# A change to a kernel

A Trainium2 kernel in Tile for eight cores. Each change is traced through the code before it is run; then its result is given, and at the end why.

## The kernel

This version passes the check below.

~~~python
import concourse.bass as bass
import concourse.tile as tile
from concourse import mybir
from concourse.kernels.custom_comms.mesh import tile_mesh_allgather_device
BF = mybir.dt.bfloat16
F32 = mybir.dt.float32
AF = mybir.ActivationFunctionType
ALU = mybir.AluOpType
AX = mybir.AxisListType
CORES = ("core_a", "core_b", "hbm")
T = 100
L = 722
NE = 8
def input_shard_spec():
    return {"x": (CORES, None, None), "ctx_1024": (CORES, None, None)}
def kernel(tc, ins, outs):
    nc = tc.nc
    out = outs[0]
    V, S, G, P = nc.vector, nc.scalar, nc.gpsimd, nc.tensor
    with tc.sbuf_pool(name="sb", bufs=1) as sb, tc.psum_pool(name="ps", bufs=1) as psp:
        def t(name, shape, dt=BF):
            return sb.tile(shape, dt, name=name)
        def bank(name, shape, dt=F32, tag="w", bufs=4):
            return psp.tile(shape, dt, name=name, tag=tag, bufs=bufs)
        def row2(ap):
            return ap.rearrange("(o c) -> o c", o=1)
        x_sb = t("x_sb", [T, 2, 512])
        nc.sync.dma_start(out=x_sb[:], in_=ins["x"].rearrange("b t d -> t b d"))
        NR = 12 + 4 + 64
        rows = t("rows", [NR, 128])
        S.dma_start(out=rows[0:12, :], in_=ins["L0_xattn_w_sim"].rearrange("(r c) -> r c", c=128))
        ctx_sb = []
        for b in range(2):
            c = t(f"ctx{b}", [128, 6, 512])
            nc.sync.dma_start(
                out=c[:, 0:5, :],
                in_=ins["ctx_1024"][b, 0:640, :].rearrange("(p t) d -> p t d", t=5),
            )
            nc.sync.dma_start(out=c[0:82, 5, :], in_=ins["ctx_1024"][b, 640:722, :])
            ctx_sb.append(c)
        wqv = sb.tile([128, 16, 512], BF, name="wqv", tag="big")
        for i in (0, 1, 2, 3):
            nc.sync.dma_start(
                out=wqv[:, 4 * i:4 * i + 4, :],
                in_=ins["L0_xattn_W_qv"][512 * i:512 * i + 512, :].rearrange("(k p) n -> p k n", p=128),
            )
        qw = t("qw", [128, 4, 512])
        nc.sync.dma_start(out=qw[:], in_=ins["L0_ffn_q_w"].rearrange("(k p) n -> p k n", p=128))
        kwc = t("kwc", [128, 4, 256])
        nc.sync.dma_start(out=kwc[:], in_=ins["L0_ffn_k_w"].rearrange("(k p) n -> p k n", p=128))
        vw = t("vw", [128, 4, 256])
        nc.sync.dma_start(out=vw[:], in_=ins["L0_ffn_v_w"].rearrange("(k p) n -> p k n", p=128))
        ow = t("ow", [128, 2, 512])
        nc.sync.dma_start(out=ow[:], in_=ins["L0_ffn_o_w"][0:256, :].rearrange("(k p) n -> p k n", p=128))
        w1s, w2s = [], []
        for e in range(NE):
            w1 = sb.tile([128, 4, 1024], BF, name=f"w1_{e}", tag="w1", bufs=5)
            nc.sync.dma_start(out=w1[:], in_=ins["L0_ffn_w1"][e].rearrange("(k p) n -> p k n", p=128))
            w2 = sb.tile([128, 8, 512], BF, name=f"w2_{e}", tag="w2", bufs=5)
            nc.sync.dma_start(out=w2[:], in_=ins["L0_ffn_w2"][e].rearrange("(k p) n -> p k n", p=128))
            w1s.append(w1)
            w2s.append(w2)
        ident = t("ident", [128, 128])
        identf = t("identf", [128, 128], F32)
        ones = t("ones", [128, 512])
        V.memset(ones[:], 1.0)
        V.memset(ident[:], 0.0)
        G.affine_select(out=ident[:], in_=ident[:], compare_op=ALU.not_equal, fill=1.0, base=0,
                        pattern=[[-1, 128]], channel_multiplier=1)
        V.memset(identf[:], 0.0)
        G.affine_select(out=identf[:], in_=identf[:], compare_op=ALU.not_equal, fill=1.0, base=0,
                        pattern=[[-1, 128]], channel_multiplier=1)
        mhalf = t("mhalf", [128, 2], F32)
        V.memset(mhalf[:], -0.5)
        BQ, QBO, KBO, VBO, RBO, GO, LW = 0, 512, 1024, 1536, 1792, 1800, 1804
        line = t("line", [128, LW])
        V.memset(line[:], 0.0)
        G.dma_start(out=line[0:1, GO:GO + 1], in_=row2(ins["g_xattn"]))
        G.dma_start(out=line[0:1, GO + 1:GO + 2], in_=row2(ins["g_ffn"]))
        G.dma_start(out=line[0:1, GO + 2:GO + 3], in_=row2(ins["L0_xattn_b_sim"]))
        G.dma_start(out=line[0:1, BQ:BQ + 512], in_=row2(ins["L0_xattn_b_qv"]))
        for u in range(2):
            G.dma_start(out=line[0:1, QBO:QBO + 512].rearrange("o (h u c) -> o h u c", u=2, c=16)[:, :, u, :],
                        in_=ins["L0_ffn_q_b"].rearrange("(o h c) -> o h c", o=1, c=32)[:, :, 0:16])
            G.dma_start(out=line[0:1, KBO:KBO + 512].rearrange("o (h u c) -> o h u c", u=2, c=16)[:, :, u, :],
                        in_=ins["L0_ffn_k_b"].rearrange("(o h c) -> o h c", o=1, c=16))
        G.dma_start(out=line[0:1, VBO:VBO + 256], in_=row2(ins["L0_ffn_v_b"]))
        G.dma_start(out=line[0:1, RBO:RBO + 8], in_=row2(ins["L0_ffn_router_b"]))
        rw = t("rw", [128, 4, 8])
        G.dma_start(out=rw[:], in_=ins["L0_ffn_router_w"].rearrange("(k p) n -> p k n", p=128))
        rows2 = t("rows2", [68, 128])
        G.dma_start(out=rows2[0:4, :], in_=ins["L0_ffn_o_b"].rearrange("(r c) -> r c", c=128))
        G.dma_start(out=rows2[4:68, :], in_=ins["L0_ffn_b1"].rearrange("e (r c) -> (e r) c", c=128))
        b2_sb = t("b2_sb", [8, 512])
        G.dma_start(out=b2_sb[:], in_=ins["L0_ffn_b2"][:, :])
        vaug = []
        for b in range(2):
            va = t(f"vaug{b}", [T, 16, 17])
            G.memset(va[:], 1.0)
            vaug.append(va)
        lom = t("lom", [128, 1], F32)
        pid_i = t("pid_i", [128, 1], mybir.dt.int32)
        G.iota(pid_i[:], pattern=[[0, 1]], base=0, channel_multiplier=1)
        V.tensor_scalar(out=pid_i[:], in0=pid_i[:], scalar1=4, scalar2=1, op0=ALU.logical_shift_right, op1=ALU.bitwise_and)
        V.tensor_copy(out=lom[:], in_=pid_i[:])
        V.tensor_scalar(out=lom[:], in0=lom[:], scalar1=-1.0, scalar2=None, op0=ALU.mult)
        def junk(n):
            for _ in range(n):
                pj = bank("junk", [128, 512], tag="w", bufs=4)
                P.matmul(pj[:], lhsT=ones[:, 0:128], rhs=ones[:, 0:512], start=True, stop=True)
        W2C, W3C = 4, 8
        OB, B1 = 0, 4
        cols = t("cols", [128, 12], F32)
        colsb = t("colsb", [128, 4])
        cols2 = t("cols2", [128, 68], F32)
        tg = t("tg", [128, 4], F32)
        def ln_stats(src, nm, nb):
            st = t(f"st_{nm}", [T, nb, 6], F32)
            mv = t(f"mv_{nm}", [T, nb, 2], F32)
            for b in range(nb):
                V.bn_stats(out=st[:, b, :], in_=src[b])
            for b in range(nb):
                V.bn_aggr(out=mv[:, b, :], in_=st[:, b, :])
            rs = t(f"rs_{nm}", [T, nb], F32)
            V.tensor_scalar(out=rs[:], in0=mv[:, :, 1], scalar1=1e-5, scalar2=None, op0=ALU.add)
            G.tensor_tensor(out=rs[:], in0=rs[:], in1=mhalf[0:T, 0:nb], op=ALU.pow)
            return mv, rs
        encT = t("encT", [128, 4, 2, T])
        encS = t("encS", [128, 4, 2, T])
        hqT = t("hqT", [128, 4, 2, T])
        ehqT = t("ehqT", [128, 4, 2, T])
        ehcT = t("ehcT", [128, 4, 2, T])
        hsT = t("hsT", [128, 4, 2, T])
        enc = t("enc", [T, 2, 512])
        ctxT = [t(f"ctxT{b}", [128, 4, L]) for b in range(2)]
        m2 = t("m2", [T, 2], F32)
        sims, E, En, ET = [None] * 2, [None] * 2, [None] * 2, [None] * 2
        def ctx_group(b, q):
            wdt = 256 if q < 2 else 210
            pc = bank(f"ctxp{b}_{q}", [128, 4, 256], BF)
            for tt in (2 * q, 2 * q + 1):
                n = 128 if tt < 5 else 82
                o = (tt % 2) * 128
                for k in range(4):
                    P.transpose(pc[:, k, o:o + n], ctx_sb[b][0:n, tt, k * 128:(k + 1) * 128], ident[0:n, 0:n])
            if (q + b) % 2 == 0:
                V.tensor_copy(out=ctxT[b][:, :, q * 256:q * 256 + wdt], in_=pc[:, :, 0:wdt])
            else:
                S.copy(out=ctxT[b][:, :, q * 256:q * 256 + wdt], in_=pc[:, :, 0:wdt])
        def sim_mm(b):
            sims[b] = bank(f"sim{b}", [T, 2, 512], tag="d", bufs=2)
            for h in range(2):
                for k in range(4):
                    P.matmul(sims[b][:, h, 0:361], lhsT=encS[:, k, b, :], rhs=ctxT[b][:, k, h * 361:(h + 1) * 361], start=k == 0, stop=k == 3)
        def sim_soft(b):
            nm = t(f"nm{b}", [T, 1], F32)
            V.tensor_reduce(out=nm[:], in_=sims[b][:, :, 0:361], axis=AX.XY, op=ALU.max, negate=True)
            G.tensor_scalar(out=m2[:, b:b + 1], in0=nm[:], scalar1=-1.0, scalar2=None, op0=ALU.mult)
            E[b] = t(f"E{b}", [T, L])
            rsum = t(f"rsum{b}", [T, 1], F32)
            S.activation(out=E[b][:].rearrange("p (h c) -> p h c", h=2), in_=sims[b][:, :, 0:361], func=AF.Exp, bias=nm[:], accum_out=rsum[:])
            rinv = t(f"rinv{b}", [T, 1], F32)
            V.reciprocal(out=rinv[:], in_=rsum[:])
            En[b] = t(f"En{b}", [T, L])
            V.tensor_scalar(out=En[b][:], in0=E[b][:], scalar1=rinv[:], scalar2=None, op0=ALU.mult)
        def et_mm(b):
            pe = bank(f"ETp{b}", [128, 6, T], BF)
            for tt in range(6):
                n = 128 if tt < 5 else 82
                P.transpose(pe[0:n, tt, :], En[b][:, tt * 128:tt * 128 + n], ident[0:T, 0:T])
            ET[b] = t(f"ET{b}", [128, 6, T])
            V.tensor_copy(out=ET[b][:, 0:3, :], in_=pe[:, 0:3, :])
            S.copy(out=ET[b][:, 3:5, :], in_=pe[:, 3:5, :])
            S.copy(out=ET[b][0:82, 5, :], in_=pe[0:82, 5, :])
        def hq_mm(b):
            ph = bank(f"hqp{b}", [128, 4, T])
            for k in range(4):
                for tt in range(6):
                    n = 128 if tt < 5 else 82
                    P.matmul(ph[:, k, :], lhsT=ctx_sb[b][0:n, tt, k * 128:(k + 1) * 128], rhs=ET[b][0:n, tt, :], start=tt == 0, stop=tt == 5)
            S.copy(out=hqT[:, :, b, :], in_=ph[:])
            V.tensor_tensor(out=ehqT[:, :, b, :], in0=ph[:], in1=encT[:, :, b, :], op=ALU.mult)
        ys = [None] * 2
        def y_part(b, part, kidx, start, stop):
            for k in range(4):
                P.matmul(ys[b][:], lhsT=part[:, k, b, :], rhs=wqv[:, kidx + k, :], start=False, stop=stop and k == 3)
        x2s, bases = [None] * 2, [None] * 2
        def x2_ln(b):
            x2 = t(f"x2_{b}", [T, 512], F32)
            V.scalar_tensor_tensor(out=x2[:], in0=ys[b][:], scalar=tg[0:T, 0:1], in1=x_sb[:, b, :], op0=ALU.mult, op1=ALU.add)
            mv, rs = ln_stats([x2[:]], f"y{b}", 1)
            hs = t(f"hs{b}", [T, 512])
            V.tensor_scalar(out=hs[:], in0=x2[:], scalar1=mv[:, 0, 0:1], scalar2=rs[:, 0:1], op0=ALU.subtract, op1=ALU.mult)
            x2s[b] = (x2, mv, rs)
            return hs
        def base_ops(b):
            x2, mv, rs = x2s[b]
            ab = t(f"ab{b}", [T, 2], F32)
            G.tensor_tensor(out=ab[:, 1:2], in0=rs[:], in1=tg[0:T, 1:2], op=ALU.mult)
            G.tensor_scalar(out=ab[:, 0:1], in0=ab[:, 1:2], scalar1=1.0, scalar2=None, op0=ALU.add)
            G.tensor_tensor(out=ab[:, 1:2], in0=ab[:, 1:2], in1=mv[:, 0, 0:1], op=ALU.mult)
            base = t(f"base{b}", [T, 512], F32)
            G.tensor_scalar(out=base[:], in0=x2[:], scalar1=ab[:, 0:1], scalar2=ab[:, 1:2], op0=ALU.mult, op1=ALU.subtract)
            bases[b] = base
        def hs_tr(b, hs):
            pt = bank(f"hsp{b}", [128, 4, T], BF)
            for k in range(4):
                P.transpose(pt[:, k, :], hs[:, k * 128:(k + 1) * 128], ident[0:T, 0:T])
            S.copy(out=hsT[:, 0:2, b, :], in_=pt[:, 0:2, :])
            V.tensor_copy(out=hsT[:, 2:4, b, :], in_=pt[:, 2:4, :])
        with tc.manual_schedule(engines={mybir.EngineType.PE}):
            junk(9)
            mv, rs = ln_stats([x_sb[:, 0, :], x_sb[:, 1, :]], "x", 2)
            for b in range(2):
                V.tensor_scalar(out=enc[:, b, :], in0=x_sb[:, b, :], scalar1=mv[:, b, 0:1], scalar2=rs[:, b:b + 1], op0=ALU.subtract, op1=ALU.mult)
            colp = bank("colp", [128, 12], BF)
            P.transpose(colp[:], rows[0:12, :], ident[0:12, 0:12])
            V.tensor_copy(out=cols[:], in_=colp[:])
            V.tensor_copy(out=colsb[:], in_=colp[:, 0:4])
            junk(4)
            pt = bank("encp", [128, 4, 2, T], BF)
            for b in range(2):
                for k in range(4):
                    P.transpose(pt[:, k, b, :], enc[:, b, k * 128:(k + 1) * 128], ident[0:T, 0:T])
            for k in range(4):
                if k < 2:
                    V.tensor_scalar(out=encS[:, k], in0=pt[:, k], scalar1=cols[:, W3C + k:W3C + k + 1],
                                    scalar2=cols[:, W2C + k:W2C + k + 1], op0=ALU.mult, op1=ALU.add)
                else:
                    S.activation(out=encS[:, k], in_=pt[:, k], func=AF.Identity, scale=cols[:, W3C + k:W3C + k + 1],
                                 bias=cols[:, W2C + k:W2C + k + 1])
            S.copy(out=encT[:], in_=pt[:])
            for q in range(3):
                ctx_group(0, q)
            sim_mm(0)
            sim_soft(0)
            for q in range(3):
                ctx_group(1, q)
            sim_mm(1)
            sim_soft(1)
            et_mm(0)
            colp2 = bank("colp2", [128, 68], BF)
            P.transpose(colp2[:], rows2[:], ident[0:68, 0:68])
            gp = bank("gp", [128, 3])
            P.matmul(gp[:], lhsT=ones[:, 0:128], rhs=line[:, GO:GO + 3], start=True, stop=True)
            pr = bank("rt", [T, 2])
            for b in range(2):
                for k in range(4):
                    P.matmul(pr[:, b:b + 1], lhsT=encT[:, k, b, :], rhs=colsb[:, k:k + 1], start=k == 0, stop=k == 3)
            S.activation(out=tg[:, 0:2], in_=gp[:, 0:2], func=AF.Tanh)
            V.tensor_copy(out=tg[:, 2:3], in_=gp[:, 2:3])
            V.tensor_scalar(out=tg[:, 3:4], in0=tg[:, 1:2], scalar1=0.3, scalar2=None, op0=ALU.mult)
            V.tensor_copy(out=cols2[:], in_=colp2[:])
            hq_mm(0)
            et_mm(1)
            r = t("r", [T, 2], F32)
            V.scalar_tensor_tensor(out=r[:], in0=m2[:], scalar=tg[0:T, 2:3], in1=pr[:], op0=ALU.add, op1=ALU.add)
            rb = t("rb", [T, 2, 128], F32)
            V.tensor_copy(out=rb[:], in_=r[:].unsqueeze(2).to_broadcast([T, 2, 128]))
            prow = bank("rrow", [128, 2, T])
            for b in range(2):
                P.matmul(prow[:, b, :], lhsT=rb[:, b, :], rhs=identf[0:T, 0:T], start=True, stop=True)
            nR = t("nR", [128, 2], F32)
            V.tensor_reduce(out=nR[:], in_=prow[:], axis=AX.X, op=ALU.max, negate=True)
            hq_mm(1)
            ecol = t("ecol", [T, 2])
            for b in range(2):
                S.activation(out=ecol[:, b:b + 1], in_=r[:, b:b + 1], func=AF.Exp, bias=nR[0:T, b:b + 1])
            phc = bank("hcp", [128, 2, 5])
            for b in range(2):
                for k in range(4):
                    P.matmul(phc[:, b, k:k + 1], lhsT=enc[:, b, k * 128:(k + 1) * 128], rhs=ecol[:, b:b + 1], start=True, stop=True)
                P.matmul(phc[:, b, 4:5], lhsT=ones[0:T, 0:128], rhs=ecol[:, b:b + 1], start=True, stop=True)
            rS = t("rS", [128, 2], F32)
            V.reciprocal(out=rS[:], in_=phc[:, :, 4])
            hc = t("hc", [128, 2, 4], F32)
            V.tensor_tensor(out=hc[:], in0=phc[:, :, 0:4], in1=rS[:].unsqueeze(2).to_broadcast([128, 2, 4]), op=ALU.mult)
            for b in range(2):
                V.tensor_tensor(out=ehcT[:, :, b, :], in0=encT[:, :, b, :], in1=hc[:, b, :].unsqueeze(2).to_broadcast([128, 4, T]), op=ALU.mult)
            for b in range(2):
                ys[b] = bank(f"y{b}", [T, 512], tag="d", bufs=2)
                P.matmul(ys[b][:], lhsT=ones[:, 0:T], rhs=line[:, BQ:BQ + 512], start=True, stop=False)
                y_part(b, encT, 0, True, False)
                y_part(b, hqT, 4, False, False)
                y_part(b, ehqT, 8, False, False)
                y_part(b, ehcT, 12, False, True)
            hss = [x2_ln(b) for b in range(2)]
            for b in range(2):
                base_ops(b)
            qd = t("qd", [128, 4, 16, 2, 16])
            kd = t("kd", [128, 4, 16, 2, 16])
            for u in range(2):
                G.tensor_copy(out=qd[:, :, :, u, :], in_=qw[:].rearrange("p k (h c) -> p k h c", c=32)[:, :, :, 0:16])
                G.tensor_copy(out=kd[:, :, :, u, :], in_=kwc[:].rearrange("p k (h c) -> p k h c", c=16))
            QT = t("QT", [128, 4, 2, T])
            KT = t("KT", [128, 4, 2, T])
            aoT = t("aoT", [128, 2, 2, T])
            for b in range(2):
                hs_tr(b, hss[b])
            for b in range(2):
                pq = bank(f"pq{b}", [128, 4, T])
                pk = bank(f"pk{b}", [128, 4, T])
                for tt in range(4):
                    c = slice(tt * 128, (tt + 1) * 128)
                    P.matmul(pq[:, tt], lhsT=line[:, QBO + tt * 128:QBO + (tt + 1) * 128], rhs=ones[:, 0:T], start=True, stop=False)
                    for k in range(4):
                        P.matmul(pq[:, tt], lhsT=qd[:, k, 4 * tt:4 * tt + 4].rearrange("p h u c -> p (h u c)"), rhs=hsT[:, k, b, :], start=False, stop=k == 3)
                for tt in range(4):
                    P.matmul(pk[:, tt], lhsT=line[:, KBO + tt * 128:KBO + (tt + 1) * 128], rhs=ones[:, 0:T], start=True, stop=False)
                    for k in range(4):
                        P.matmul(pk[:, tt], lhsT=kd[:, k, 4 * tt:4 * tt + 4].rearrange("p h u c -> p (h u c)"), rhs=hsT[:, k, b, :], start=False, stop=k == 3)
                qhi = t(f"qhi{b}", [128, 4, T])
                S.copy(out=qhi[:], in_=pq[:])
                V.scalar_tensor_tensor(out=QT[:, :, b, :], in0=qhi[:], scalar=lom[:], in1=pq[:], op0=ALU.mult, op1=ALU.add)
                S.copy(out=KT[:, :, b, :], in_=pk[:])
            nm16 = [t(f"nm16_{b}", [T, 4, 4]) for b in range(2)]
            def s_mm(b):
                for g in range(2):
                    psn = bank(f"S{b}{g}", [T, 2, 512], tag="d", bufs=2)
                    for a2 in range(2):
                        a = 2 * g + a2
                        for tt in range(4):
                            P.matmul(psn[:, a2, tt * T:(tt + 1) * T], lhsT=QT[32 * a:32 * a + 32, tt, b, :], rhs=KT[32 * a:32 * a + 32, tt, b, :], start=True, stop=True)
                    V.tensor_reduce(out=nm16[b][:, 2 * g:2 * g + 2, :], in_=psn[:, :, 0:400].rearrange("p a (q s) -> p a q s", q=4), axis=AX.X, op=ALU.max, negate=True)
            psts = [[None] * 4 for _ in range(2)]
            def st_mm(b):
                for a in range(4):
                    pst = bank(f"ST{b}{a}", [T, 4, T])
                    psts[b][a] = pst
                    for tt in range(4):
                        P.matmul(pst[:, tt, :], lhsT=KT[32 * a:32 * a + 32, tt, b, :], rhs=QT[32 * a:32 * a + 32, tt, b, :], start=tt == 0, stop=False, skip_group_check=True)
            EA = [[None] * 4 for _ in range(2)]
            def mx_mm(b):
                for a in range(4):
                    pst = psts[b][a]
                    for tt in range(4):
                        P.matmul(pst[:, tt, :], lhsT=nm16[b][:, a, tt:tt + 1].to_broadcast([T, T]), rhs=ident[0:T, 0:T], start=False, stop=tt == 3, skip_group_check=True)
                    EA[b][a] = t(f"EA{b}{a}", [T, 4, T])
                    S.activation(out=EA[b][a][:], in_=pst[:], func=AF.Exp, scale=0.25)
            def v_mm(b):
                pv = bank(f"pv{b}", [T, 256])
                P.matmul(pv[:], lhsT=ones[:, 0:T], rhs=line[:, VBO:VBO + 256], start=True, stop=False)
                for k in range(4):
                    P.matmul(pv[:], lhsT=hsT[:, k, b, :], rhs=vw[:, k, :], start=False, stop=k == 3)
                V.tensor_copy(out=vaug[b][:, :, 0:16], in_=pv[:].rearrange("p (h c) -> p h c", c=16))
            def av_mm(b):
                pao = bank(f"ao{b}", [T, 16, 17])
                for a in range(4):
                    for tt in range(4):
                        h = 4 * tt + a
                        P.matmul(pao[:, h, :], lhsT=EA[b][a][:, tt, :], rhs=vaug[b][:, h, :], start=True, stop=True)
                rec = t(f"rec{b}", [T, 16], F32)
                V.reciprocal(out=rec[:], in_=pao[:, :, 16])
                aon = t(f"aon{b}", [T, 256])
                V.tensor_tensor(out=aon[:].rearrange("p (h c) -> p h c", c=16), in0=pao[:, :, 0:16], in1=rec[:].unsqueeze(2).to_broadcast([T, 16, 16]), op=ALU.mult)
                return aon
            def ao_tr(b, aon):
                pa = bank(f"aoTp{b}", [128, 2, T], BF)
                for k in range(2):
                    P.transpose(pa[:, k, :], aon[:, k * 128:(k + 1) * 128], ident[0:T, 0:T])
                V.tensor_copy(out=aoT[:, :, b, :], in_=pa[:])
            s_mm(0)
            v_mm(0)
            v_mm(1)
            s_mm(1)
            st_mm(0)
            mx_mm(0)
            st_mm(1)
            mx_mm(1)
            aon0 = av_mm(0)
            aon1 = av_mm(1)
            ao_tr(0, aon0)
            ao_tr(1, aon1)
            mT = t("mT", [128, 4, 2, T])
            for th in range(2):
                pm = bank(f"pm{th}", [128, 2, 2, T])
                for u in range(2):
                    tt = 2 * th + u
                    for k in range(2):
                        P.matmul(pm[:, u], lhsT=ow[:, k, tt * 128:(tt + 1) * 128], rhs=aoT[:, k], start=k == 0, stop=k == 1)
                    if u == 0:
                        S.activation(out=mT[:, tt], in_=pm[:, u], func=AF.Identity, bias=cols2[:, OB + tt:OB + tt + 1])
                    else:
                        V.tensor_scalar(out=mT[:, tt], in0=pm[:, u], scalar1=cols2[:, OB + tt:OB + tt + 1], scalar2=None, op0=ALU.add)
            pl = bank("pl", [T, 2, 8])
            for b in range(2):
                P.matmul(pl[:, b, :], lhsT=ones[:, 0:T], rhs=line[:, RBO:RBO + 8], start=True, stop=False)
                for k in range(4):
                    P.matmul(pl[:, b, :], lhsT=mT[:, k, b, :], rhs=rw[:, k, :], start=False, stop=k == 3)
            top = t("top", [T, 2, 8], F32)
            ex = t("ex", [T, 2, 8], F32)
            zs = t("zs", [T, 2], F32)
            nmx = t("nmx", [T, 2], F32)
            V.tensor_reduce(out=nmx[:], in_=pl[:], axis=AX.X, op=ALU.max, negate=True)
            for b in range(2):
                S.activation(out=ex[:, b, :], in_=pl[:, b, :], func=AF.Exp, bias=nmx[:, b:b + 1], accum_out=zs[:, b:b + 1])
            for b in range(2):
                V.max(out=top[:, b, :], in_=pl[:, b, :])
            pr_ = t("prb", [T, 2, 8], F32)
            sm = t("sm", [T, 2], F32)
            for b in range(2):
                V.scalar_tensor_tensor(out=pr_[:, b, :], in0=pl[:, b, :], scalar=top[:, b, 1:2], in1=ex[:, b, :], op0=ALU.is_ge, op1=ALU.mult, accum_out=sm[:, b:b + 1])
            V.scalar_tensor_tensor(out=sm[:], in0=zs[:], scalar=1e-8, in1=sm[:], op0=ALU.mult, op1=ALU.add)
            V.reciprocal(out=sm[:], in_=sm[:])
            comb = t("comb", [T, 2, 8])
            V.tensor_tensor(out=comb[:], in0=pr_[:], in1=sm[:].unsqueeze(2).to_broadcast([T, 2, 8]), op=ALU.mult)
            cb = t("cb", [128, 8, 2, T])
            combT = t("combT", [8, 2, T])
            def cb_mm(es):
                for b in range(2):
                    pcb = bank(f"pcb{b}{es[0]}", [128, 4, T])
                    for u, e in enumerate(es):
                        P.matmul(pcb[:, u, :], lhsT=comb[:, b, e:e + 1].to_broadcast([T, 128]), rhs=ident[0:T, 0:T], start=True, stop=True)
                    V.tensor_copy(out=cb[:, es[0]:es[0] + 4, b, :], in_=pcb[:])
            acc = bank("acc", [128, 2, 512], tag="d", bufs=2)
            pend = []
            first = [True] * 4
            def second(e, f, hw, last):
                for dt_ in range(4):
                    P.matmul(acc[:, dt_ // 2, (dt_ % 2) * 200:(dt_ % 2) * 200 + 200], lhsT=w2s[e][:, f, dt_ * 128:(dt_ + 1) * 128], rhs=hw, start=first[dt_] and dt_ % 2 == 0, stop=last, skip_group_check=True)
                    first[dt_] = False
            def h1_mm(e, f):
                p1 = bank(f"h{e}_{f}", [128, 2 * T])
                for k in range(4):
                    P.matmul(p1[:], lhsT=w1s[e][:, k, f * 128:(f + 1) * 128], rhs=mT[:, k], start=k == 0, stop=k == 3)
                g1 = sb.tile([128, 2 * T], BF, name=f"g{e}_{f}", tag="g1", bufs=5)
                S.activation(out=g1[:], in_=p1[:], func=AF.Gelu, bias=cols2[:, B1 + e * 8 + f:B1 + e * 8 + f + 1])
                return g1
            def hw_op(e, f, g1):
                hw = sb.tile([128, 2 * T], BF, name=f"hw{e}_{f}", tag="hw", bufs=5)
                V.tensor_tensor(out=hw[:], in0=g1[:], in1=cb[:, e].rearrange("p b t -> p (b t)"), op=ALU.mult)
                pend.append((e, f, hw[:]))
            pre = [h1_mm(0, f) for f in range(3)]
            cb_mm((0, 1, 2, 3))
            for f in range(3):
                hw_op(0, f, pre[f])
            for e in range(NE):
                for f in range(8):
                    if e == 0 and f < 3:
                        continue
                    hw_op(e, f, h1_mm(e, f))
                    second(*pend.pop(0), False)
                    if e == 0 and f == 5:
                        cb_mm((4, 5, 6, 7))
                        pct = bank("pct", [8, 2, T], BF)
                        for b in range(2):
                            P.transpose(pct[:, b, :], comb[:, b, :], ident[0:T, 0:T])
                        V.tensor_copy(out=combT[:], in_=pct[:])
                    if e == 1 and f == 0:
                        for dt_ in range(4):
                            P.matmul(acc[:, dt_ // 2, (dt_ % 2) * 200:(dt_ % 2) * 200 + 200], lhsT=b2_sb[:, dt_ * 128:(dt_ + 1) * 128], rhs=combT[:], start=False, stop=False, skip_group_check=True)
            while pend:
                it = pend.pop(0)
                second(*it, not pend)
        moT = t("moT", [128, 4, 2, T])
        V.tensor_copy(out=moT[:, 0:2].rearrange("p a b t -> p (a b t)"), in_=acc[:, 0, 0:400])
        S.copy(out=moT[:, 2:4].rearrange("p a b t -> p (a b t)"), in_=acc[:, 1, 0:400])
        mine = t("mine", [T, 2, 512])
        for b in range(2):
            po = bank(f"po{b}", [T, 512], BF)
            for k in range(4):
                P.transpose(po[:, k * 128:(k + 1) * 128], moT[:, k, b, :], ident[:])
            V.scalar_tensor_tensor(out=mine[:, b, :], in0=po[:], scalar=tg[0:T, 3:4], in1=bases[b][:], op0=ALU.mult, op1=ALU.add)
        every = sb.tile([T, 8, 2, 512], BF, name="every", tag="big")
        tile_mesh_allgather_device(
            tc, every[:].rearrange("p r b d -> p r (b d)"), mine[:].rearrange("p b d -> p (b d)"),
            "R p f -> S p R f", replica_groups=[list(range(8))],
        )
        nc.sync.dma_start(out=out.rearrange("(r b) t d -> t r b d", r=8), in_=every[:])
~~~

## The check

Each version is built for the chip and then run in the instruction-level simulator with its race detector on. The run must end, and the outputs must be finite and agree with the reference within bounds. A version can fail by a data race, a semaphore race, a deadlock, NaN or inf, wrong values, a read of memory that it has not written, or a refusal by the build. The simulator fills memory that was never written with NaN and refuses most reads of bytes that still belong to an earlier tile. Tile gives a tile its slot at its first write; tiles of one tag take their slots in the order in which the code first writes them, while other ready work may be reordered; a deadlock over slots is found when the kernel is built. The race detector takes semaphore waits and drains, with what follows from them, as order. Queue order serves between TensorE's matmuls and transposes, except in the row-tile case below; on another engine it does not order a compute instruction's write after an earlier compute instruction's read, whatever the distance. It also counts as data races, when nothing orders them, two engines on one PSUM bank and 32-partition quadrant, reads included; two matmuls from different row tiles of one tiling mode into one bank and quadrant; and two Pool instructions in which different Q7 cores both read or both write the same 16 partitions, the cores being counted from each operand's start partition. A wait on an engine's compute instruction covers its earlier compute instructions. Most reads of SBUF or PSUM bytes last written under another tensor's name are refused, padding included.

## Change 1, to the kernel above

~~~diff
--- before.py
+++ after.py
@@ -24,6 +24,9 @@
             return psp.tile(shape, dt, name=name, tag=tag, bufs=bufs)
         def row2(ap):
             return ap.rearrange("(o c) -> o c", o=1)
+        BQ, QBO, KBO, VBO, RBO, GO, LW = 0, 512, 1024, 1536, 1792, 1800, 1804
+        line = t("line", [128, LW])
+        V.memset(line[:], 0.0)
         x_sb = t("x_sb", [T, 2, 512])
         nc.sync.dma_start(out=x_sb[:], in_=ins["x"].rearrange("b t d -> t b d"))
         NR = 12 + 4 + 64
@@ -52,6 +55,15 @@
         nc.sync.dma_start(out=vw[:], in_=ins["L0_ffn_v_w"].rearrange("(k p) n -> p k n", p=128))
         ow = t("ow", [128, 2, 512])
         nc.sync.dma_start(out=ow[:], in_=ins["L0_ffn_o_w"][0:256, :].rearrange("(k p) n -> p k n", p=128))
+        rw = t("rw", [128, 4, 8])
+        nc.sync.dma_start(out=rw[:], in_=ins["L0_ffn_router_w"].rearrange("(k p) n -> p k n", p=128))
+        nc.sync.dma_start(out=line[0:1, VBO:VBO + 256], in_=row2(ins["L0_ffn_v_b"]))
+        nc.sync.dma_start(out=line[0:1, RBO:RBO + 8], in_=row2(ins["L0_ffn_router_b"]))
+        rows2 = t("rows2", [68, 128])
+        nc.sync.dma_start(out=rows2[0:4, :], in_=ins["L0_ffn_o_b"].rearrange("(r c) -> r c", c=128))
+        nc.sync.dma_start(out=rows2[4:68, :], in_=ins["L0_ffn_b1"].rearrange("e (r c) -> (e r) c", c=128))
+        b2_sb = t("b2_sb", [8, 512])
+        nc.sync.dma_start(out=b2_sb[:], in_=ins["L0_ffn_b2"][:, :])
         w1s, w2s = [], []
         for e in range(NE):
             w1 = sb.tile([128, 4, 1024], BF, name=f"w1_{e}", tag="w1", bufs=5)
@@ -70,29 +82,19 @@
         V.memset(identf[:], 0.0)
         G.affine_select(out=identf[:], in_=identf[:], compare_op=ALU.not_equal, fill=1.0, base=0,
                         pattern=[[-1, 128]], channel_multiplier=1)
+        econst = t("econst", [128, 16], F32)
+        V.memset(econst[:], 2.718281828459045)
         mhalf = t("mhalf", [128, 2], F32)
         V.memset(mhalf[:], -0.5)
-        BQ, QBO, KBO, VBO, RBO, GO, LW = 0, 512, 1024, 1536, 1792, 1800, 1804
-        line = t("line", [128, LW])
-        V.memset(line[:], 0.0)
-        G.dma_start(out=line[0:1, GO:GO + 1], in_=row2(ins["g_xattn"]))
-        G.dma_start(out=line[0:1, GO + 1:GO + 2], in_=row2(ins["g_ffn"]))
-        G.dma_start(out=line[0:1, GO + 2:GO + 3], in_=row2(ins["L0_xattn_b_sim"]))
-        G.dma_start(out=line[0:1, BQ:BQ + 512], in_=row2(ins["L0_xattn_b_qv"]))
         for u in range(2):
             G.dma_start(out=line[0:1, QBO:QBO + 512].rearrange("o (h u c) -> o h u c", u=2, c=16)[:, :, u, :],
                         in_=ins["L0_ffn_q_b"].rearrange("(o h c) -> o h c", o=1, c=32)[:, :, 0:16])
             G.dma_start(out=line[0:1, KBO:KBO + 512].rearrange("o (h u c) -> o h u c", u=2, c=16)[:, :, u, :],
                         in_=ins["L0_ffn_k_b"].rearrange("(o h c) -> o h c", o=1, c=16))
-        G.dma_start(out=line[0:1, VBO:VBO + 256], in_=row2(ins["L0_ffn_v_b"]))
-        G.dma_start(out=line[0:1, RBO:RBO + 8], in_=row2(ins["L0_ffn_router_b"]))
-        rw = t("rw", [128, 4, 8])
-        G.dma_start(out=rw[:], in_=ins["L0_ffn_router_w"].rearrange("(k p) n -> p k n", p=128))
-        rows2 = t("rows2", [68, 128])
-        G.dma_start(out=rows2[0:4, :], in_=ins["L0_ffn_o_b"].rearrange("(r c) -> r c", c=128))
-        G.dma_start(out=rows2[4:68, :], in_=ins["L0_ffn_b1"].rearrange("e (r c) -> (e r) c", c=128))
-        b2_sb = t("b2_sb", [8, 512])
-        G.dma_start(out=b2_sb[:], in_=ins["L0_ffn_b2"][:, :])
+        G.dma_start(out=line[0:1, GO:GO + 1], in_=row2(ins["g_xattn"]))
+        G.dma_start(out=line[0:1, GO + 1:GO + 2], in_=row2(ins["g_ffn"]))
+        G.dma_start(out=line[0:1, GO + 2:GO + 3], in_=row2(ins["L0_xattn_b_sim"]))
+        G.dma_start(out=line[0:1, BQ:BQ + 512], in_=row2(ins["L0_xattn_b_qv"]))
         vaug = []
         for b in range(2):
             va = t(f"vaug{b}", [T, 16, 17])
@@ -184,6 +186,14 @@
         def y_part(b, part, kidx, start, stop):
             for k in range(4):
                 P.matmul(ys[b][:], lhsT=part[:, k, b, :], rhs=wqv[:, kidx + k, :], start=False, stop=stop and k == 3)
+        def y_begin(b):
+            ys[b] = bank(f"y{b}", [T, 512], tag="d", bufs=2)
+            P.matmul(ys[b][:], lhsT=ones[:, 0:T], rhs=line[:, BQ:BQ + 512], start=True, stop=False)
+            y_part(b, encT, 0, True, False)
+        def y_end(b):
+            y_part(b, hqT, 4, False, False)
+            y_part(b, ehqT, 8, False, False)
+            y_part(b, ehcT, 12, False, True)
         x2s, bases = [None] * 2, [None] * 2
         def x2_ln(b):
             x2 = t(f"x2_{b}", [T, 512], F32)
@@ -208,7 +218,7 @@
                 P.transpose(pt[:, k, :], hs[:, k * 128:(k + 1) * 128], ident[0:T, 0:T])
             S.copy(out=hsT[:, 0:2, b, :], in_=pt[:, 0:2, :])
             V.tensor_copy(out=hsT[:, 2:4, b, :], in_=pt[:, 2:4, :])
-        with tc.manual_schedule(engines={mybir.EngineType.PE}):
+        with tc.manual_schedule(engines={mybir.EngineType.PE, mybir.EngineType.Pool}):
             junk(9)
             mv, rs = ln_stats([x_sb[:, 0, :], x_sb[:, 1, :]], "x", 2)
             for b in range(2):
@@ -238,7 +248,6 @@
                 ctx_group(1, q)
             sim_mm(1)
             sim_soft(1)
-            et_mm(0)
             colp2 = bank("colp2", [128, 68], BF)
             P.transpose(colp2[:], rows2[:], ident[0:68, 0:68])
             gp = bank("gp", [128, 3])
@@ -250,8 +259,10 @@
             S.activation(out=tg[:, 0:2], in_=gp[:, 0:2], func=AF.Tanh)
             V.tensor_copy(out=tg[:, 2:3], in_=gp[:, 2:3])
             V.tensor_scalar(out=tg[:, 3:4], in0=tg[:, 1:2], scalar1=0.3, scalar2=None, op0=ALU.mult)
-            V.tensor_copy(out=cols2[:], in_=colp2[:])
+            y_begin(0)
+            et_mm(0)
             hq_mm(0)
+            y_begin(1)
             et_mm(1)
             r = t("r", [T, 2], F32)
             V.scalar_tensor_tensor(out=r[:], in0=m2[:], scalar=tg[0:T, 2:3], in1=pr[:], op0=ALU.add, op1=ALU.add)
@@ -277,16 +288,10 @@
             V.tensor_tensor(out=hc[:], in0=phc[:, :, 0:4], in1=rS[:].unsqueeze(2).to_broadcast([128, 2, 4]), op=ALU.mult)
             for b in range(2):
                 V.tensor_tensor(out=ehcT[:, :, b, :], in0=encT[:, :, b, :], in1=hc[:, b, :].unsqueeze(2).to_broadcast([128, 4, T]), op=ALU.mult)
-            for b in range(2):
-                ys[b] = bank(f"y{b}", [T, 512], tag="d", bufs=2)
-                P.matmul(ys[b][:], lhsT=ones[:, 0:T], rhs=line[:, BQ:BQ + 512], start=True, stop=False)
-                y_part(b, encT, 0, True, False)
-                y_part(b, hqT, 4, False, False)
-                y_part(b, ehqT, 8, False, False)
-                y_part(b, ehcT, 12, False, True)
+            y_end(0)
+            y_end(1)
+            V.tensor_copy(out=cols2[:], in_=colp2[:])
             hss = [x2_ln(b) for b in range(2)]
-            for b in range(2):
-                base_ops(b)
             qd = t("qd", [128, 4, 16, 2, 16])
             kd = t("kd", [128, 4, 16, 2, 16])
             for u in range(2):
@@ -295,9 +300,7 @@
             QT = t("QT", [128, 4, 2, T])
             KT = t("KT", [128, 4, 2, T])
             aoT = t("aoT", [128, 2, 2, T])
-            for b in range(2):
-                hs_tr(b, hss[b])
-            for b in range(2):
+            def qk_mm(b):
                 pq = bank(f"pq{b}", [128, 4, T])
                 pk = bank(f"pk{b}", [128, 4, T])
                 for tt in range(4):
@@ -359,18 +362,26 @@
                 for k in range(2):
                     P.transpose(pa[:, k, :], aon[:, k * 128:(k + 1) * 128], ident[0:T, 0:T])
                 V.tensor_copy(out=aoT[:, :, b, :], in_=pa[:])
+            hs_tr(0, hss[0])
+            qk_mm(0)
+            hs_tr(1, hss[1])
             s_mm(0)
+            qk_mm(1)
+            st_mm(0)
+            mx_mm(0)
+            s_mm(1)
             v_mm(0)
             v_mm(1)
-            s_mm(1)
-            st_mm(0)
-            mx_mm(0)
+            aon0 = av_mm(0)
             st_mm(1)
+            ao_tr(0, aon0)
             mx_mm(1)
-            aon0 = av_mm(0)
             aon1 = av_mm(1)
-            ao_tr(0, aon0)
             ao_tr(1, aon1)
+            dmy = t("dmy", [1, 1])
+            S.activation(out=dmy[:], in_=EA[1][3][0:1, 0, 0:1], func=AF.Gelu)
+            for b in range(2):
+                base_ops(b)
             mT = t("mT", [128, 4, 2, T])
             for th in range(2):
                 pm = bank(f"pm{th}", [128, 2, 2, T])
@@ -392,14 +403,16 @@
             zs = t("zs", [T, 2], F32)
             nmx = t("nmx", [T, 2], F32)
             V.tensor_reduce(out=nmx[:], in_=pl[:], axis=AX.X, op=ALU.max, negate=True)
-            for b in range(2):
-                S.activation(out=ex[:, b, :], in_=pl[:, b, :], func=AF.Exp, bias=nmx[:, b:b + 1], accum_out=zs[:, b:b + 1])
+            dl = t("dl", [T, 2, 8], F32)
+            V.tensor_tensor(out=dl[:], in0=pl[:], in1=nmx[:].unsqueeze(2).to_broadcast([T, 2, 8]), op=ALU.add)
+            G.tensor_tensor(out=ex[:], in0=econst[0:T, :].rearrange("p (b e) -> p b e", b=2), in1=dl[:], op=ALU.pow)
             for b in range(2):
                 V.max(out=top[:, b, :], in_=pl[:, b, :])
             pr_ = t("prb", [T, 2, 8], F32)
             sm = t("sm", [T, 2], F32)
             for b in range(2):
                 V.scalar_tensor_tensor(out=pr_[:, b, :], in0=pl[:, b, :], scalar=top[:, b, 1:2], in1=ex[:, b, :], op0=ALU.is_ge, op1=ALU.mult, accum_out=sm[:, b:b + 1])
+            V.tensor_reduce(out=zs[:], in_=ex[:], axis=AX.X, op=ALU.add)
             V.scalar_tensor_tensor(out=sm[:], in0=zs[:], scalar=1e-8, in1=sm[:], op0=ALU.mult, op1=ALU.add)
             V.reciprocal(out=sm[:], in_=sm[:])
             comb = t("comb", [T, 2, 8])
@@ -423,20 +436,20 @@
                 p1 = bank(f"h{e}_{f}", [128, 2 * T])
                 for k in range(4):
                     P.matmul(p1[:], lhsT=w1s[e][:, k, f * 128:(f + 1) * 128], rhs=mT[:, k], start=k == 0, stop=k == 3)
-                g1 = sb.tile([128, 2 * T], BF, name=f"g{e}_{f}", tag="g1", bufs=5)
+                g1 = sb.tile([128, 2 * T], BF, name=f"g{e}_{f}", tag="g1", bufs=6)
                 S.activation(out=g1[:], in_=p1[:], func=AF.Gelu, bias=cols2[:, B1 + e * 8 + f:B1 + e * 8 + f + 1])
                 return g1
             def hw_op(e, f, g1):
-                hw = sb.tile([128, 2 * T], BF, name=f"hw{e}_{f}", tag="hw", bufs=5)
+                hw = sb.tile([128, 2 * T], BF, name=f"hw{e}_{f}", tag="hw", bufs=6)
                 V.tensor_tensor(out=hw[:], in0=g1[:], in1=cb[:, e].rearrange("p b t -> p (b t)"), op=ALU.mult)
                 pend.append((e, f, hw[:]))
-            pre = [h1_mm(0, f) for f in range(3)]
+            pre = [h1_mm(0, f) for f in range(4)]
             cb_mm((0, 1, 2, 3))
-            for f in range(3):
+            for f in range(4):
                 hw_op(0, f, pre[f])
             for e in range(NE):
                 for f in range(8):
-                    if e == 0 and f < 3:
+                    if e == 0 and f < 4:
                         continue
                     hw_op(e, f, h1_mm(e, f))
                     second(*pend.pop(0), False)
~~~

### Trace

1. Hunks in diff order.
- `line` and its memset move to the top, ahead of the loads.
- `rw`, `rows2`, `b2_sb` and the VBO and RBO parts of `line` move from the G queue to the sync queue, ahead of the w1/w2 loop.
- `econst` [128,16] F32 is added. The remaining G DMAs into `line` are reordered: QBO/KBO first, then GO, then BQ.
- `y_begin` and `y_end` split the y accumulation (tag "d", 2 slots).
- Pool joins PE in `manual_schedule`.
- `et_mm(0)` moves after `y_begin(0)`, `y_begin(1)` goes before `et_mm(1)`, and the `cols2` copy moves after `y_end(1)`.
- `base_ops` moves to after attention. The q/k loop becomes `qk_mm(b)`.
- The attention calls are reordered (tags "w" and "d"), and a dummy Gelu `dmy` is added.
- The router exp becomes `dl` plus a Pool `pow` on `econst`, and `zs` becomes a reduce.
- `g1` and `hw` go from 5 to 6 bufs. The prologue goes from 3 to 4 tiles.

2. `line`: who writes before the reads? `V.memset(line[:], 0.0)` is now first, and all DMAs to row 0 follow it in code, so Tile orders them after it. The pieces are BQ 0..511, QBO 512..1023, KBO 1024..1535, VBO 1536..1791, RBO 1792..1799 and GO 1800..1802, each still written. `gp` reads GO:GO+3, which is 1800..1802. Covered.

3. Sync-queue moves: could they block behind w1/w2? The w1 tag has 5 slots, so the load for e=5 waits for expert 0's matmuls. The moved DMAs stand before `w1s, w2s = [], []`, so none sits behind that wait. The Trainium skill says a casting DMA is SWDGE only, so a source dtype differing from bf16 would be refused on sync. The input dtypes are not printed. `L0_xattn_w_sim` and the weights already go to bf16 tiles through HWDGE queues, which points to bf16 inputs but does not settle these six. This stays a small residual risk.

4. `y_begin` and tag "d". First-write order is sim0, sim1, y0, y1, S00, S01, S10, S11, acc. y0 needs sim0 released, by the reduce and the Exp of `sim_soft(0)`. Both run on V and S and need no later PE work. y1 needs sim1 in the same way. The open y0 group lies in its own bank, so the `start=True` matmuls of `hq_mm` and `et_mm`, in "w" banks, clear none of its bits. S00 waits for y0's reader `x2_ln(0)`, which stands earlier. This tag closes.

5. Late `cols2` copy: can `colp2` starve tag "w"? The tiles are colp2, gp, rt, ETp0, hqp0, ETp1, rrow, hqp1, hcp over 4 slots. gp is freed by the tanh and the copy into `tg`. Even with colp2 and rt held, two slots remain for ETp0 and hqp0, and each is drained by V and S. The copy is V work and V is not under manual order, so it may also be issued once the transpose is done. Closed.

6. Pool in code order: rs_x, m2 for b=0 and b=1, pow for y0 and y1, four qd/kd copies, base_ops(0) and (1), then the ex pow. Each depends only on PE work that stands before it in code, and the PE work that needs qd and kd comes after. `base_ops` reads `x2s[b]`, set in `x2_ln`. No cycle.

7. Router exp. `dl` takes `pl` (PSUM) and `nmx` (SBUF): one PSUM input on V, which is legal. The Pool pow reads `econst` and `dl`, both SBUF F32 with 16 values per partition; Pool touches no PSUM. e^(pl−max) equals the former Exp. `zs` is written by `V.tensor_reduce` before its use in the `sm` line. Closes.

8. Attention order and tag "w", with `bank(..., tag="w", bufs=4)`. `hs_tr(0)` takes hsp0, `qk_mm(0)` pq0 and pk0, `hs_tr(1)` hsp1, `qk_mm(1)` pq1 and pk1. Each is drained by S or V copies. Then `st_mm(0)` takes ST00, ST01, ST02 and ST03: all four slots. Each is still needed by `mx_mm(0)`, which accumulates with `start=False` and is then read by the Exp. `mx_mm(0)` follows at once and opens no new "w" tile, and its `nm16[0]` comes from `s_mm(0)`, already issued. All four are released.

9. Next come `s_mm(1)` (tag "d"), then pv0, pv1 and `aon0 = av_mm(0)` with ao0. pv0 and pv1 are freed by the copies into `vaug`, and ao0 by `rec` and `aon`. `vaug` is written before `av_mm(0)` reads it.

10. Then the lines are:
`st_mm(1)`
`ao_tr(0, aon0)`
`mx_mm(1)`.
`st_mm(1)` writes ST10, ST11, ST12 and ST13, which take all four "w" slots once pv0, pv1 and ao0 are freed. `ao_tr(0, ...)` then runs `pa = bank(f"aoTp{b}", [128, 2, T], BF)`, which also has tag "w", and its first write is `P.transpose(pa[:, k, :], ...)`. Is any slot free at that point? An ST1a slot is free only after its last access: the matmul in `mx_mm(1)` on `psts[1][a]` and the Exp into `EA[1][a]`. Those matmuls stand after the transpose on PE.

11. Could the scheduler put `mx_mm(1)` ahead of the transpose? The block is `tc.manual_schedule(engines={mybir.EngineType.PE, mybir.EngineType.Pool})`, so PE keeps code order. Could `pa` use another pool or a fifth slot? `bank` gives it the default `tag="w", bufs=4`, and "d" is a separate tag. Tag "w" uses 4 banks and tag "d" 2 slots of 2 banks, so all 8 banks are claimed. The earlier order, `st_mm(1)`, `mx_mm(1)`, `av_mm`, `ao_tr`, opened nothing in "w" between st and mx. Here the transpose waits for a slot of ST10..ST13, and their release waits for matmuls behind that transpose on PE. The cycle closes on every schedule.

12. Remaining places. `dmy` reads `EA[1][3][0:1, 0, 0:1]`, written by the Exp. In the prologue four `h1_mm` tiles h0_0..h0_3 fill "w", are freed by the Gelu on S, and pcb0 follows; no PE work is needed to free them. `pend` holds at most 5 hw tiles against 6 bufs. These close.

13. Weighing: the input dtype of the moved DMAs is a possible fault only. The slot cycle of step 10 is certain, since five live "w" tiles are asked of four slots under fixed PE order. The forecast is a deadlock over slots found at build time, at the first transpose of `ao_tr(0, aon0)`.

Verdict before the run: it deadlocks (chance of passing: 3 in 100).

### Result

The version deadlocked.

~~~text
concourse.bass_interp.DeadlockException: Deadlock detected!
Tile w1_5_154 (needed by I-155, InstDMACopy from kernel.py::70) is waiting for a slot of tag 'w1' of pool 'sb' (bufs=5); all of that tag's slots are held by w1_0_134, w1_1_138, w1_2_142, w1_3_146, w1_4_150.
Tile w2_5_156 (needed by I-157, InstDMACopy from kernel.py::72) is waiting for a slot of tag 'w2' of pool 'sb' (bufs=5); all of that tag's slots are held by w2_0_136, w2_1_140, w2_2_144, w2_3_148, w2_4_152.
Tile aoTp0_805 (needed by I-806, InstMatmult from kernel.py::363) is waiting for a slot of tag 'w' of pool 'ps' (bufs=4); all of that tag's slots are held by ST10_785, ST11_790, ST12_795, ST13_800.
If the tiles on a line above must be live at the same time, raise bufs= for their tag or give some of them another tag.
Core 0, ins I-159, InstDMACopy from kernel.py::70 deadlocked waiting for instruction I-155, InstDMACopy from kernel.py::70 to start in instruction I-159
Core 0, ins I-161, InstDMACopy from kernel.py::72 deadlocked waiting for instruction I-157, InstDMACopy from kernel.py::72 to start in instruction I-161
Core 0, ins I-163, InstDMACopy from kernel.py::70 deadlocked waiting for instruction I-159, InstDMACopy from kernel.py::70 to start in instruction I-163
Core 0, ins I-165, InstDMACopy from kernel.py::72 deadlocked waiting for instruction I-161, InstDMACopy from kernel.py::72 to start in instruction I-165
Core 0, ins I-807, InstMatmult from kernel.py::363 deadlocked waiting for instruction I-806, InstMatmult from kernel.py::363 to start in instruction I-807
Core 0, ins I-808, InstTensorCopy from kernel.py::364 deadlocked waiting for instruction I-807, InstMatmult from kernel.py::363 to complete in instruction I-808
Core 0, ins I-808, InstTensorCopy from kernel.py::364 deadlocked waiting for instruction I-806, InstMatmult from kernel.py::363 to complete in instruction I-808
[cut]
~~~

## Trying a fix

Step 10 found this fault. `aoTp0_805`, needed by I-806, is the fifth "w" tile, asked for while ST10_785, ST11_790, ST12_795 and ST13_800 hold all four slots; `mx_mm(1)`, which frees them, stands behind it on PE. The repair must put `mx_mm(1)` first.

~~~diff
--- before.py
+++ after.py
@@ -375,6 +375,6 @@
             aon0 = av_mm(0)
             st_mm(1)
+            mx_mm(1)
             ao_tr(0, aon0)
-            mx_mm(1)
             aon1 = av_mm(1)
             ao_tr(1, aon1)
~~~

With `mx_mm(1)` directly after `st_mm(1)`, its matmuls and Exps release ST10 to ST13 before aoTp0 asks for a slot. `mx_mm(1)` opens no "w" tile and `nm16[1]` comes from the earlier `s_mm(1)`. The w1_5 and w2_5 waits then end once expert 0 runs. No tile is added. What remains is a fault that the deadlock hid, such as a race or the router `pow`; the traced lines show none. Chance of passing: 90 in 100.

The patched version passed the check.

The run confirms that the slot cycle is gone and that no second fault was behind it in the check; the patched version was not run on a chip. The patch cures the fault, giving up the `aon0` transposes between `st_mm(1)` and `mx_mm(1)`. "The repair must put `mx_mm(1)` first" is too strong: `ao_tr(0, aon0)` before `st_mm(1)` would also break this cycle, though no run tested it.

## Why change 1 failed

The rule that decides the case comes from the check's text: a tile takes its slot at its first write, and a deadlock over slots is found when the kernel is built. `tc.manual_schedule` lists PE, so PE keeps code order. Before the change, `mx_mm(1)` and both `av_mm` calls stood between `st_mm(1)` and `ao_tr(0, aon0)`, so the Exps could free the slots first.

On a chip. The build stops while the instructions are being ordered, so no program exists and nothing reaches a chip.

The trace in hindsight. Steps 10 and 11 decided it, and both hold. Recounted: 4 "w" banks plus 2 two-bank "d" slots make 8 banks, and `pend` reaches 5 against 6 bufs. Step 3 was left open because the input dtypes are not printed; the patched version keeps those sync DMAs and passes, so the doubt is settled for this check. The arrangements that steps 4 to 9 and 12 cleared stand in the patched version too.

To carry over. When calls are reordered on an engine under manual schedule, list the tiles of each tag live at every new tile's first write on that engine; if they fill `bufs` and the release of each depends on work later on that engine, the build deadlocks.
